# A change to a kernel

A Trainium2 kernel in raw Bass. Each change is traced through the code before it is run; then its result is given, and at the end why.

## The inputs

From the reference program:

~~~python
kernel_name = 'mk_recurrent_d1_jaxref_r8_3ea9d3'
~~~

The reference program's inputs, by name, type and shape:

~~~text
L0_attn_x: float32 [4, 512, 128]
L0_attn_Wq: float32 [8, 128, 128]
L0_attn_Wk: float32 [8, 128, 128]
L0_attn_Wv: float32 [8, 128, 128]
L0_ffn_ln_g: float32 [128]
L0_ffn_ln_b: float32 [128]
L0_ffn_w_qkv: float32 [3072, 128]
L0_ffn_w_lo: float32 [128, 1024]
L0_ffn_rt_q: float32 [2, 128]
L0_ffn_rt_kv: float32 [2, 128]
L0_ffn_qnorm_g: float32 [2, 128]
L0_ffn_cnorm_g: float32 [2, 128]
L0_ffn_null_kv: float32 [2, 2, 16, 1, 64]
L0_ffn_w_q: float32 [2, 1024, 128]
L0_ffn_w_kv: float32 [2, 2048, 128]
L0_ffn_w_out: float32 [2, 128, 1024]
~~~

## The kernel

This version passes the check below. Parts that the changes do not touch are left out, as marked.

~~~python
from contextlib import ExitStack
import numpy as np
import concourse.bass as bass
from concourse import mybir
P = 128
B, N, D = 4, 512, 128
BLK = N // P
NB = B * BLK
HA = 8
DH = 64
H = 16
PAIRS = H // 2
W = 64
NW = N // W
ON_ACT = (3, 4)
WQ = NW - 1
G = 2
NQ, NKV = 32, 128
# ... lines 19 to 25 stand in the diff
TAKEN = -3.0e38
EPS = [max(4.0 * 0.7**i, 0.03) for i in range(NITER + 1)]
LOWEST = -87.33655
SCALE = DH**-0.5
UNITS = 4
# ... lines 31 to 35 left out
def kv_row(w, g, b):
    return (w - KV_W0) * G * B + g * B + b
def q_row(w, g, b):
    return w * G * B + g * B + b
def shape_constants():
    f = np.float32
    c = {}
    c["ident"] = np.eye(P, dtype=f)
    i = np.arange(P)
# ... lines 45 to 47 left out
    cos, sin = np.cos(ang).astype(f), np.sin(ang).astype(f)
    c["cos"] = np.tile(cos.T, (P // (DH // 2), 1))
    c["sin"] = np.tile(sin.T, (P // (DH // 2), 1))
    q, odd = np.arange(P)[:, None] % W, np.arange(P)[:, None] // W == 1
    col = np.arange(BLK * P)[None, :]
    k, i, late = col % W, col // P, col % P // W == 1
    own = late == odd
    see = np.where(own, k <= q, k >= q) & ~(~odd & late & (i == 0))
    c["window"] = np.where(see, 0.0, NEG).astype(f)
    rmask = np.zeros((P, CTX), f)
    rinvk = np.ones((P, 1), f)
    half = np.zeros((P, 3), f)
    for g in range(G):
        for b in range(B):
            for w in range(KV_W0, WQ):
                rmask[kv_row(w, g, b), W * (w + 1):] = NEG
                rinvk[kv_row(w, g, b)] = 1.0 / (NKV * 9.0 / 8.0)
            for w in range(WQ):
                r = Q_AT + q_row(w, g, b)
                rmask[r, W:] = NEG
                rinvk[r] = 1.0 / (NQ * 9.0 / 8.0)
                odd = (w + 1) % 2
                half[r] = [NQ * odd, 1 - odd, odd]
# ... lines 71 to 82 stand in the diff
        def sb(name, shape, dt=F32):
            return ctx.enter_context(nc.sbuf_tensor(name, shape, dt))
        def sem(name):
            return ctx.enter_context(nc.semaphore(name))
        x = sb("x", [P, NB, D])
        xhat = sb("xhat", [P, NB, D])
        G2 = sb("G2", [P, G * H, D])
        W2C = sb("W2C", [P, G * H, D])
        sT = sb("sT", [P, B, N])
        loc = sb("loc", [P, B, N])
        ident = sb("ident", [P, P])
        identb = sb("identb", [P, P], BF16)
        causal = sb("causal", [P, P])
        zerob = sb("zerob", [P, N], BF16)
        cos = sb("cos", [P, N])
        sin = sb("sin", [P, N])
        windowf = sb("windowf", [P, BLK * P])
        windowb = sb("windowb", [P, BLK * P], BF16)
        windowx = sb("windowx", [P, BLK * P], BF16)
        rmask = sb("rmask", [P, CTX])
# ... lines 103 to 109 stand in the diff
        lnb = sb("lnb", [P, 1])
        qg = sb("qg", [P, G])
        nkv = sb("nkv", [P, 2, G, PAIRS])
# ... lines 113 to 120 left out
        RS = sb("RS", [P, CTX])
        RU = sb("RU", [P, CTX])
        RE = sb("RE", [P, CTX])
        rsmax = sb("rsmax", [P, 1])
        rm = sb("rm", [P, 1])
        rna = sb("rna", [P, 1])
        rsum = sb("rsum", [P, 1])
# ... lines 128 to 135 stand in the diff
        rcnt = sb("rcnt", [P, BLK, B])
        EARLY = 14848
        early = sb("early", [P, EARLY])
        STAGE = 13824
        stage = sb("stage", [P, STAGE])
        def part(region, at, shape):
            size = int(np.prod(shape))
            names = "abcdef"[:len(shape)]
            v = region[:, at:at + size]
            if len(shape) == 1:
                return v, at + size
            spec = f"p ({' '.join(names)}) -> p {' '.join(names)}"
            return v.rearrange(spec, **{n: s for n, s in zip(names, shape)}), at + size
        o = 0
        xnT, o = part(early, o, [B, N])
        xlnT, o = part(early, o, [B, N])
# ... lines 152 to 169 left out
        before_routed = o
        nkb, o = part(stage, o, [G, PAIRS, H])
        nvb, o = part(stage, o, [G, PAIRS, H])
        routed_weights = o
# ... lines 174 to 176 left out
        co, o = part(stage, o, [G * PAIRS, D])
        assert o <= STAGE, o
# ... lines 179 to 184 left out
        yT, o = part(stage, o, [2, N])
        vN, o = part(stage, o, [2, BLK, D])
        simA, o = part(stage, o, [2, 3, N])
        assert o <= before_routed, o
        end_of_a = o
        o = 0
        pB, o = part(stage, o, [2, NW, P])
        pTB, o = part(stage, o, [NW, P])
        vS, o = part(stage, o, [2, BLK, P])
        vB, o = part(stage, o, [2, BLK, P])
        assert o <= before_routed, o
# ... lines 196 to 201 stand in the diff
        assert o <= EARLY, o
        nmB = sb("nmB", [P, 2, NW])
        rsB = sb("rsB", [P, 2, NW])
# ... lines 205 to 208 left out
        U, o = part(early, o, [WQ, H, NQ])
        assert o <= dead_in_b - PAIRS * D, o
        OHQ, o = part(early, dead_in_b, [NB, P])
        assert o <= after_b, o
        axC, o = part(early, after_b, [H, WQ, NQ])
        pTC, o = part(early, o, [2, 4 * P])
        assert o <= EARLY, o
        o = 0
        oT, o = part(stage, o, [B, BLK, G, W])
        OHS, o = part(stage, o, [2, BLK, P])
# ... lines 219 to 232 stand in the diff
        pnC = sb("pnC", [P, WQ * 4])
        rsC = sb("rsC", [P, 3, 4])
        riC = sb("riC", [P, WQ * 4])
        pnall = sb("pnall", [P, WQ * 4])
        pn16 = sb("pn16", [P, WQ * 4, 4])
        pnT = sb("pnT", [H, WQ * NQ])
        ps = ctx.enter_context(nc.psum_tensor("ps", [P, 8, N], F32))
# ... lines 240 to 254 left out
        s_xhat = sem("s_xhat")
# ... lines 256 to 260 left out
        w_in = sem("w_in")
# ... lines 262 to 276 left out
        codes = sem("codes")
        qk_out = sem("qk_out")
        roped = sem("roped")
# ... lines 280 to 295 left out
        loc_in = sem("loc_in")
# ... lines 297 to 300 left out
        qsel_in = sem("qsel_in")
        oT_zero = sem("oT_zero")
        u_out = sem("u_out")
        u_act = sem("u_act")
# ... lines 305 to 312 stand in the diff
        csim_out = sem("csim_out")
        cmax_in = sem("cmax_in")
        cexp_in = sem("cexp_in")
# ... lines 316 to 318 left out
        cax_out = sem("cax_out")
# ... lines 320 to 334 left out
        def at_least(eng, s, n):
            if not isinstance(n, int) or n > 0:
                eng.wait_ge(s, n)
# ... lines 338 to 349 left out
        LAST = (G - 1, B - 1, G * B - 1)
# ... lines 351 to 355 left out
        STEP_HEADS = NITER // UNITS
        NU = B * PAIRS
        NG = NU // 2
# ... lines 359 to 361 left out
        W_NULL, W_W2C = 2 * UNITS, 2 * UNITS + 1
        @block.sync
        def _(sp):
            xv = dram["x"].rearrange("b (k p) d -> p (b k) d", p=P)
            for b in range(B):
                sp.dma_start(x[:, b * BLK:(b + 1) * BLK, :], xv[:, b * BLK:(b + 1) * BLK, :]).then_inc(s_x[b], 16)
            sp.dma_start(aq[:], dram["Wq"].rearrange("h e d -> e h d")).then_inc(s_wa, 16)
            sp.dma_start(ak[:], dram["Wk"].rearrange("h e d -> e h d")).then_inc(s_wa, 16)
            sp.dma_start(ident[:], dram["ident"]).then_inc(s_ident, 16)
            sp.dma_start(bv, dram["bv"]).then_inc(s_wb, 16)
            sp.dma_start(bo, dram["bo"]).then_inc(s_wb, 16)
            sp.dma_start(rtq[:], dram["rt_q"]).then_inc(s_const, 16)
            sp.dma_start(rtk[:], dram["rt_kv"]).then_inc(s_const, 16)
            sp.dma_start(lng[:], dram["ln_g"]).then_inc(s_const, 16)
            sp.dma_start(lnb[:], dram["ln_b"]).then_inc(s_const, 16)
# ... lines 377 to 389 stand in the diff
                    for h in range(2):
                        at, to = W * a + DH // 2 * h, DH * h + DH // 2 * f
                        sp.dma_start(qkT[to:to + DH // 2, j % 2, qk, a, :],
                                     rot[at:at + DH // 2, qk, f, :]).then_inc(qk_placed[qk][a], 16)
            for j in range(NG):
                if j >= 2:
                    for h in range(2):
                        sp.wait_ge(sim_out[h], 4 * (j - 1))
# ... lines 398 to 400 left out
            for b in range(B):
                sp.wait_ge(res_in, b + 1)
                sp.dma_start(ov[:, b * BLK:(b + 1) * BLK, :], res[:, b * BLK:(b + 1) * BLK, :]).then_inc(s_out, 16)
            sp.wait_ge(s_out, 16 * B)
        @block.gpsimd
        def _(pool):
# ... lines 407 to 414 left out
            for w in range(KV_W0, WQ):
                for g in range(G):
                    at = kv_row(w, g, 0)
# ... lines 418 to 420 left out
            for w in range(WQ):
                for g in range(G):
                    at = w * B * Q_ROWS + q_row(w, g, 0)
                    last = pool.tensor_copy(flat[:, at:at + (B - 1) * (Q_ROWS + 1) + 1:Q_ROWS + 1],
                                            rtq[:, g:g + 1].broadcast_to([P, B]))
            pool.drain()
            pool.tensor_copy(identb[:], ident[:]).then_inc(s_rt, 1)
            for i, t in enumerate((nkb, nvb)):
                for hf in range(2):
                    rows = slice(hf * DH, (hf + 1) * DH)
                    pool.drain()
                    for g in range(G):
                        flat = t[rows, g].rearrange("p a b -> p (a b)")
                        last = pool.tensor_copy(flat[:, hf::H + 2], nkv[rows, i, g, :])
            last.then_inc(s_null, 1)
            pool.drain()
            pool.memset(zerob[:], 0.0)
            pool.tensor_copy(windowb[:], windowf[:]).then_inc(s_bf, 1)
            pool.wait_ge(prep_in, J_GA + 2)
            def head(h):
                at_least(pool, y_out, 4 * h)
                pool.tensor_copy(gscr[:], GA[:, h, :]).then_inc(g_loaded, 1)
# ... lines 443 to 452 left out
            def add(s):
                k, qk = s % 2, s % 2
                pool.wait_ge(sT_in, 2 if s == 0 else B)
                pool.wait_ge(roped, s + 1)
# ... lines 457 to 459 left out
                for f in range(2):
# ... lines 461 to 464 left out
                    pool.tensor_tensor(to, a, b, (ALU.subtract, ALU.add)[f]).then_inc(rot_in, 1)
# ... lines 466 to 473 left out
            def pick_columns(b):
                if b == 0:
                    pool.wait_ge(qcode_in, 1)
                for j in range(BLK):
                    for g in range(G):
                        r = g * B + b
# ... lines 480 to 485 stand in the diff
            pool.memset(vS[W:P, :, 0, :], 0.0).then_inc(vS_zero, 1)
            pool.drain()
            add(1)
# ... lines 489 to 494 stand in the diff
                if u + 4 < NU:
# ... lines 496 to 519 stand in the diff
                pool.wait_ge(ft_in, 3 * b + 3)
                pool.tensor_tensor(sN[:, b % 2].rearrange("p j n -> p (j n)"),
                                   sN[:, b % 2].rearrange("p j n -> p (j n)"),
                                   yN[:, b % 2].rearrange("p j n -> p (j n)"), ALU.mult).then_inc(sy_ready, 1)
        @block.tensor
        def _(pe):
            def bank(i, n=1):
                return ps[:, i] if n == 1 else ps[:, i:i + n]
            def job(k):
                at_least(pe, prep_in, k - 3)
                return bank(4 + k % 4)
            def product(to, j, lhs, rhs):
                for k in range(4):
                    h = 8 * (j // 2) + 2 * k + j % 2
                    rows = slice(DH * (h % 2), DH * (h % 2 + 1))
                    t = pe.matmul(to[:, k * D:(k + 1) * D], lhs[rows, h // 2, :], rhs[rows, h // 2, :],
# ... lines 536 to 583 left out
            def a_y(h, b, jobs=0):
# ... lines 585 to 587 left out
                if jobs:
                    pe.wait_ge(w_in, min(jobs, W_W2C + W2C_IN_A))
# ... lines 590 to 637 left out
            def score_weights(job, prior):
# ... lines 639 to 642 left out
                for k in range(4):
                    for j, i in ((job, 7), (job + 1, 3)):
                        h = 8 * (j // 2) + 2 * k + j % 2
                        rows = slice(DH * (h % 2), DH * (h % 2 + 1))
# ... lines 647 to 652 left out
            def b_project(s):
                j, qk = divmod(s, 2)
                b, p = divmod(2 * j, PAIRS)
                if s > 0:
                    pe.wait_ge(roped, s)
# ... lines 658 to 662 left out
            def head(h, first, last):
                for b in range(UNITS):
                    nh, nb = (h, b + 1) if b < UNITS - 1 else (h + 1, 0)
                    more = not (last and b == UNITS - 1)
                    at = W_W2C + 2 * b
                    jobs = (at, at + 1) if last and 2 * b < W2C_IN_A else ()
                    ready = (0, 4, 6, 8)[b] if first else 0
                    a_scores(h, b, 0)
                    if b > 0:
                        a_sums(h, b - 1, 2)
                    elif not first:
                        a_sums(h - 1, UNITS - 1, 2)
                    if last and b > 0:
                        close(b - 1)
                    if not more:
                        pe.wait_ge(s_wq, 1)
                        pe.wait_ge(sT_in, 2)
                        b_project(0)
                    if more:
                        a_y(nh, nb, ready if first else at if last and b > 0 else W_NULL + 1)
                    a_scores(h, b, 1)
                    if more and (jobs or first):
                        a_v(nh, nb)
                    if first and b == B - 1:
                        clear_sums(b)
                    a_sums(h, b, 0)
                    if first:
                        if b == 0:
                            score_weights(0, prior=4 * h + b + 2)
                    elif jobs and more:
                        weights(jobs[0], prior=4 * h + b + 2)
                    elif more:
                        a_v(nh, nb)
                    a_scores(h, b, 2)
                    a_sums(h, b, 1)
                    if jobs and more:
                        weights(jobs[1], prior=4 * h + b + 2)
                    if first and b < UNITS - 1:
                        score_weights(2 * b + 2, prior=4 * h + b + 2)
                    if first and b == UNITS - 1:
                        weights(W_NULL, prior=4 * h + b + 2)
            sweep(pe, HA, head)
            b_project(1)
# ... lines 706 to 717 stand in the diff
                pe.transpose(ps[:, 5, 0:Q_ROWS], qhalf[rows, :], ident[rows, rows]).then_inc(code_out, 1)
            def b_values(u):
                b, p = divmod(u, PAIRS)
                if u == 0:
                    pe.wait_ge(sT_in, UNITS - 1)
# ... lines 723 to 728 left out
            def b_scores(u):
                if u > 0:
                    pe.wait_ge(exp_in, 2 * u)
                for h, odd in ((0, 0), (1, 1), (0, 1), (1, 0)):
                    rows = slice(DH * h, DH * (h + 1))
                    pe.matmul(ps[W * odd:W * (odd + 1), 4 + h, :], identb[rows, rows],
                              (windowb if odd == h else windowx)[rows, :], start=True, stop=True)
# ... lines 736 to 740 left out
                for i in range(BLK):
                    for h, odd in ((0, 0), (1, 1), (0, 1), (1, 0)):
                        rows = slice(DH * h, DH * (h + 1))
# ... lines 744 to 753 left out
            def b_turn_probs(u):
                pe.wait_ge(vB_in, min(u + 2, NU))
# ... lines 756 to 762 left out
            def b_mix(u):
# ... lines 764 to 767 left out
                for i in range(BLK):
                    for odd in range(2):
                        w = 2 * i + odd
                        for h in range(2):
                            rows = slice(DH * h, DH * (h + 1))
# ... lines 773 to 776 left out
            def b_out(u):
                b, p = divmod(u, PAIRS)
                if p == 0 and b > 0:
                    pe.wait_ge(loc_in, b)
                pe.wait_ge(ax_in, u + 1)
                pe.matmul(bank(7), bo[:, p, :], axB[:, u % 2, :], start=(p == 0), stop=(p == PAIRS - 1)).then_inc(out_done, 1)
            def pick_queries(b):
                pe.wait_ge(ohq_in, b + 1)
                if b < 2:
                    pe.wait_ge(roped, NU)
                else:
                    pe.wait_ge(qsel_in, b - 1)
# ... lines 789 to 792 left out
            def late_weights(n):
                for j in (n, n + 1):
                    pe.wait_ge(w_in, W_W2C + max(j - 1, W2C_IN_A))
                    product(bank(6 + j % 2), j, cv, co).then_inc(w_out, 1)
            pe.wait_ge(v_in, UNITS * HA)
# ... lines 798 to 806 left out
            pe.wait_ge(w_in, W_W2C + 8)
            pe.wait_ge(vS_zero, 1)
            pe.wait_ge(s_swapped, 2)
            for u in range(NU):
# ... lines 811 to 817 left out
                if u + 1 < NU:
                    b_values(u + 1)
                if u + 4 < NU:
                    b_project(u + 4)
                elif u + 2 >= NU:
                    at = 2 * (u + 2 - NU)
                    pick_queries(at)
# ... lines 825 to 844 stand in the diff
                elif s == 0:
                    at_least(pe, cout_in, it - 1)
                for i in range(2):
                    t = pe.matmul(ps[:, s % 2, i * WQ * NQ:(i + 1) * WQ * NQ], G2[:, g * H + 2 * s + i, :],
                                  qsel[:, g, bass.ds(b, 1), NQ:].rearrange("p o n -> p (o n)"),
                                  start=True, stop=True)
                t.then_inc(u_out, 1)
            def nulls():
                for g in range(G):
                    for b in range(B):
                        for hf in range(2):
                            n = min(P, (WQ - 4 * hf) * NQ)
                            at = (g * B * 2 + b * 2 + hf) * H
                            t = pe.matmul(ps[0:n, 5, at:at + H], qsel[:, g, b, NQ + hf * P:NQ + hf * P + n], NK[:, g, :],
                                          start=True, stop=True)
                t.then_inc(null_out, 1)
            def scores(it, w):
                k, n = max(w - 1, 0), (W if w == 0 else P)
                pe.wait_ge(xt_in, it * 6 + k + 1)
# ... lines 864 to 881 left out
            def mix(it, w):
                n = W if w == 0 else P
                pe.wait_ge(cpT_in, it * WQ + w + 1)
                at_least(pe, cax_in, it * WQ + w)
                pe.matmul(ps[:, 2, :], XN[0:n, max(w - 1, 0), :], pTC[0:n, w % 2, :],
                          start=True, stop=True).then_inc(cax_out, 1)
            def null_probs(it):
                pe.wait_ge(pn16_in, it + 1)
                for w in range(WQ):
                    t = pe.matmul(ps[0:H, 1, 256 + w * NQ:256 + (w + 1) * NQ],
                                  pn16[:, 4 * w:4 * w + 4, :].rearrange("p a b -> p (a b)"), fold[:],
                                  start=True, stop=True)
                t.then_inc(pnT_out, 1)
            def project(g, it, part):
                if part == 0:
                    pe.wait_ge(cax_in, it * WQ + WQ)
                for h in range(part * H // 2, (part + 1) * H // 2):
                    pe.matmul(ps[:, 0, 0:WQ * NQ], W2C[:, g * H + h, :],
                              axC[:, h].rearrange("p w q -> p (w q)"), start=(h == 0), stop=False)
                if part == 1:
                    pe.wait_ge(pnT_in, it + 1)
                    pe.matmul(ps[:, 0, 0:WQ * NQ], NV[:, g, :], pnT[:], start=False, stop=True).then_inc(cout_out, 1)
# ... lines 904 to 910 stand in the diff
                expand(g, b, it, 0)
                expand(g, b, it, 1)
                if before:
# ... lines 914 to 916 left out
                turn(it, 0)
                expand(g, b, it, 2)
                if before:
                    mix(pit, 4)
                expand(g, b, it, 3)
                if before:
                    turn_probs(pit, 6)
                else:
# ... lines 925 to 931 stand in the diff
                turn(it, 1)
                expand(g, b, it, 6)
                expand(g, b, it, 7)
                if before:
# ... lines 936 to 942 stand in the diff
                if before:
                    project(pg, pit, 0)
                else:
                    pe.wait_ge(loc_in, B)
                scores(it, 2)
                if before:
                    null_probs(pit)
                turn_probs(it, 0)
# ... lines 951 to 958 stand in the diff
                    turn_probs(it, w + 1)
                    mix(it, w)
            sequences(pe, sequence)
            def turn_back(b, early=True, late=True):
                at_least(pe, ft_in, 3 * b)
                if early:
                    for j in range(BLK):
                        to = slice(j * P, (j + 1) * P)
                        t = pe.transpose(ps[:, 4, to], OHQ[:, b * BLK + j, :], ident[:])
                    t.then_inc(ft_out, 1)
                    for j in range(BLK):
                        to = slice(j * P, (j + 1) * P)
                        t = pe.transpose(ps[:, 7, to], sT[:, b, to], ident[:])
                    t.then_inc(ft_out, 1)
                if late:
                    for j in range(BLK):
                        to = slice(j * P, (j + 1) * P)
                        t = pe.transpose(ps[:, 6, to], oT[:, b, j].rearrange("p g s -> p (g s)"), ident[:])
# ... lines 977 to 985 left out
            g, _, it = LAST
# ... lines 987 to 1005 left out
        def _(act):
# ... lines 1007 to 1014 left out
            def evacuate(j0, n, to):
                for j in range(n):
                    act.activation(to[:, 4 * j:4 * j + 4, :], job(j0 + j).rearrange("p (a b) -> p a b", b=D),
                                   ACT.Copy).then_inc(prep_in, 1)
            def by_half(to, j):
                at = 8 * (j // 2) + j % 2
# ... lines 1021 to 1028 left out
            for b in range(B):
                act.activation(xnT[:, b, :], job(J_XNT + b), ACT.Copy).then_inc(prep_in, 1)
# ... lines 1031 to 1035 left out
            def descend(i, first=False):
# ... lines 1037 to 1041 left out
                act.activation(rln[:], rsum[:], ACT.Ln, scale=rinvk[:, 0:1]).then_inc(r_l, 1)
            def a_y(h, b):
                act.wait_ge(y_out, 4 * h + b + 1)
                act.activation(yT[:, b % 2, :], ps[:, 7, :], ACT.Copy).then_inc(y_in, 1)
            def a_relu(h, b, s):
                act.wait_ge(sc_out, 3 * (4 * h + b) + s + 1)
                n = (N, 2 * P)[s - 1]
                act.activation(simA[:, b % 2, s, 0:n], ps[:, 4 + s, 0:n], ACT.Relu,
                               scale=1.0 / N).then_inc(relu_in, 1)
            def weights(job, at=7):
# ... lines 1052 to 1061 left out
                t.then_inc(w_in, 1)
            a_y(0, 0)
            def head(h, first=False, last=False, steps=False, jobs=None):
                for b in range(UNITS):
                    if not (last and b == UNITS - 1):
                        a_y(*((h, b + 1) if b < UNITS - 1 else (h + 1, 0)))
                    busy = jobs is not None and not (last and 2 * b >= W2C_IN_A)
                    a_relu(h, b, 1)
                    if first and b == 0:
                        weights(0)
                        weights(1, 3)
                    elif busy and not first:
                        weights(jobs + 2 * b)
                    a_relu(h, b, 2)
                    if steps:
                        descend(4 * h + b, first=(first and b == 0))
                    if first and b < UNITS - 1:
                        weights(2 * b + 2)
                        weights(2 * b + 3, 3)
                    elif busy and not first:
                        weights(jobs + 2 * b + 1)
                if jobs == 0:
                    weights(W_NULL)
# ... lines 1085 to 1090 left out
            def b_exp(u, h):
# ... lines 1092 to 1094 left out
                for i in range(BLK):
                    at = BLK * h + i
# ... lines 1097 to 1099 left out
            def b_probs(u):
                for h in range(2):
                    act.wait_ge(pT_out, 2 * u + h + 1)
                    act.activation(pTB[:, BLK * h:BLK * (h + 1)], ps[:, 2 + h].rearrange("p (i n) -> p i n", n=P),
                                   ACT.Copy).then_inc(pT_in, 1)
            def b_mixed(u):
# ... lines 1106 to 1108 left out
                act.activation(axB[:, u % 2, :], ps[:, 6, :], ACT.Copy).then_inc(ax_in, 1)
            def b_valued(u):
                act.wait_ge(vB_out, u + 1)
                act.activation(vB[:, u % 2], ps[:, 2, :].rearrange("p (k d) -> p k d", d=P), ACT.Copy).then_inc(vB_in, 1)
            def b_local(b):
                act.wait_ge(out_done, PAIRS * (b + 1))
                act.activation(loc[:, b, :], ps[:, 7, :], ACT.Copy).then_inc(loc_in, 1)
            act.preload_act_table_set("exp_and_others")
            b_valued(0)
            for j in range(W2C_IN_A, 8):
                weights(W_W2C + j, 6 + j % 2)
            for u in range(NU):
# ... lines 1121 to 1125 left out
                    b_mixed(u - 1)
                if u + 1 < NU:
                    b_valued(u + 1)
# ... lines 1129 to 1140 stand in the diff
                               ps[:, 0, 0:2 * WQ * NQ].rearrange("p (h w q) -> p h w q", h=2, q=NQ),
                               ACT.Copy, scale=cgs[:, g:g + 1]).then_inc(u_act, 1)
            def probs(it, w):
# ... lines 1144 to 1149 left out
            def probs_turned(it, w):
                n = W if w == 0 else P
                act.wait_ge(cpT_out, it * WQ + w + 1)
                at_least(act, cax_out, it * WQ + w - 1)
                act.activation(pTC[0:n, w % 2, :], ps[0:n, 3, :], ACT.Copy).then_inc(cpT_in, 1)
            def mixed(it, w):
                act.wait_ge(cax_out, it * WQ + w + 1)
                act.activation(axC[:, :, w, :], ps[:, 2, :].rearrange("p (h q) -> p h q", q=NQ),
                               ACT.Copy).then_inc(cax_in, 1)
            def projected(g, b, it):
                act.wait_ge(cout_out, it + 1)
                act.activation(oT[:, bass.ds(b, 1), 0, g, NQ:].rearrange("p o s -> p (o s)"), ps[:, 0, 0:NQ], ACT.Copy)
                act.activation(oT[:, bass.ds(b, 1), 1:, g, :].rearrange("p o j s -> p (o j) s"),
                               ps[:, 0, NQ:WQ * NQ].rearrange("p (j s) -> p j s", s=W),
                               ACT.Copy).then_inc(cout_in, 1)
# ... lines 1165 to 1171 stand in the diff
                turned(it, 0)
                expanded(g, it, 2)
                if before:
                    mixed(before[2], 4)
# ... lines 1176 to 1182 stand in the diff
                expanded(g, it, 6)
                if before:
# ... lines 1185 to 1191 stand in the diff
                probs(it, 2)
                if before:
                    projected(*before)
# ... lines 1195 to 1202 stand in the diff
                        turned(it, w + 3)
                    if w + 1 in ON_ACT:
                        probs_turned(it, w + 1)
                    probs(it, w + 3)
            sequences(act, sequence)
            def turned_back(b, parts=(0, 1, 2)):
                for i in parts:
                    t, k = ((OHS, 4), (sN, 7), (oN, 6))[i]
                    act.wait_ge(ft_out, 3 * b + i + 1)
                    if i == 0:
                        at_least(act, fin_out, b - 1)
                    if i == 1:
                        at_least(act, res_in, b - 1)
                    act.activation(t[:, b % 2], ps[:, k, :].rearrange("p (j n) -> p j n", j=BLK),
                                   ACT.Copy).then_inc(ft_in, 1)
            def exps(b):
                act.wait_ge(y_ready, b + 1)
                at_least(act, res_in, b - 1)
                act.activation(eN[:, b % 2], yN[:, b % 2], ACT.Tanh).then_inc(e_ready, 1)
# ... lines 1222 to 1238 left out
        def _(dve):
# ... lines 1240 to 1257 left out
            dve.tensor_scalar(var3[:, 0, :], mv[:, :, 1], 1e-5, None, ALU.add).then_inc(s_var, 1)
# ... lines 1259 to 1270 left out
            dve.tensor_scalar(var3[:, 2, :], tmp3[:, 0, :], 1e-24 / D, 2.0**40, ALU.max, ALU.mult).then_inc(s_var, 1)
# ... lines 1272 to 1279 left out
            t.then_inc(s_xhat, 1)
# ... lines 1281 to 1283 left out
            qrows = slice(Q_AT, Q_AT + Q_ROWS)
# ... lines 1285 to 1297 left out
            def descend(i):
# ... lines 1299 to 1301 left out
                dve.tensor_scalar(RU[:], RS[:], rna[:, 0:1], rm[:, 0:1], ALU.min, ALU.subtract).then_inc(r_u, 1)
            def pick(rows, n):
                dve.max(rm8[rows, :], RU[rows, 0:n])
                dve.drain()
                dve.match_replace(RU[rows, 0:n], rm8[rows, :], RU[rows, 0:n], TAKEN)
                dve.drain()
# ... lines 1308 to 1310 left out
            def a_diag(h, b):
                dve.wait_ge(sc_out, 3 * (4 * h + b) + 1)
                blocks = lambda t: t.rearrange("p (m n) -> p m n", n=P)
                dve.scalar_tensor_tensor(out=blocks(simA[:, b % 2, 0, :]), in0=blocks(ps[:, 4, :]), scalar=0.0,
                                         in1=causal[:].unsqueeze(1).broadcast_to([P, BLK, P]),
                                         op0=ALU.max, op1=ALU.mult).then_inc(diag_in, 1)
            a_v(0, 0)
            for to in range(2):
                dve.tensor_copy(windowx[W * to:W * (to + 1), :],
                                windowf[W * (1 - to):W * (2 - to), :]).then_inc(s_swapped, 1)
            def exponents():
                new_bound(NITER - 1)
                dve.tensor_scalar(RU[:], RS[:], rna[:, 0:1], 0.0, ALU.subtract, ALU.min)
                dve.drain()
# ... lines 1325 to 1372 stand in the diff
                if s >= 2:
                    dve.wait_ge(rot_in, 2 * (s - 1))
                for to, table in ((rc, cos), (rs, sin)):
                    t = dve.tensor_tensor(to[:, k], ps[:, 0:2], table[:].unsqueeze(1).broadcast_to([P, 2, N]), ALU.mult)
                t.then_inc(roped, 1)
            dve.wait_ge(w_in, W_NULL + 1)
            b_rope(0)
            b_rope(1)
# ... lines 1381 to 1390 stand in the diff
            dve.drain()
            gb = G * B
            dve.tensor_copy(qcode[:, 0, :], qrow_t[:, 0:gb])
            odd_even = qrow_t[:, gb:].rearrange("p (j o r) -> p j o r", o=2, r=gb)
            dve.tensor_tensor(qcode[:, 1:, :], odd_even[:, :, 0, :], odd_even[:, :, 1, :], ALU.add)
# ... lines 1396 to 1398 left out
            dve.tensor_tensor(rcnt[:], rcount[:, :, 0:B], rcount[:, :, B:], ALU.add)
            dve.drain()
            dve.tensor_scalar(rcnt[:], rcnt[:], 1.0, 2.0, ALU.add, ALU.mult)
# ... lines 1402 to 1408 left out
            def b_norm(u, h):
                at = slice(BLK * h, BLK * (h + 1))
# ... lines 1411 to 1413 left out
                dve.tensor_tensor(pB[:, u % 2, at], pB[:, u % 2, at],
                                  riB[:, at].unsqueeze(2).broadcast_to([P, BLK, P]), ALU.mult).then_inc(norm_in, 1)
            dve.wait_ge(pv_done, B)
            def picked(b):
# ... lines 1418 to 1420 left out
                dve.tensor_copy(qsel[:, :, b, :].rearrange("p g (j s) -> p g j s", s=W),
                                ps[:, b % 2, :].rearrange("p (j g s) -> p g j s", g=G, s=W)).then_inc(qsel_in, 1)
            b_rope(3)
            for u in range(NU):
# ... lines 1425 to 1429 left out
                elif u + 2 >= NU:
                    at = 2 * (u + 2 - NU)
# ... lines 1432 to 1434 left out
            def expanded(g, it, s):
                dve.wait_ge(u_out, it * 8 + s + 1)
                dve.tensor_scalar(U[:, :, 2 * s:2 * s + 2, :].rearrange("p w h q -> p h w q"),
                                  ps[:, 1, 0:2 * WQ * NQ].rearrange("p (h w q) -> p h w q", h=2, q=NQ),
                                  cgs[:, g:g + 1], None, ALU.mult).then_inc(u_dve, 1)
            def null_logits():
                dve.wait_ge(null_out, 1)
                for wi in range(4):
                    for h4 in range(4):
                        pick = 1 if wi < WQ - 4 else 2
# ... lines 1445 to 1461 left out
            def norms(it, w):
                n, k = (W if w == 0 else P), w % 3
                dve.wait_ge(cexp_in, it * WQ + w + 1)
                at = slice(4 * w, 4 * w + 4)
# ... lines 1466 to 1469 left out
                dve.tensor_tensor(pC[:, k, :, 0:n], pC[:, k, :, 0:n],
                                  riC[:, at].unsqueeze(2).broadcast_to([P, 4, n]), ALU.mult).then_inc(cnorm_in, 1)
# ... lines 1472 to 1476 left out
            def spread_null(it):
# ... lines 1478 to 1481 left out
                dve.tensor_tensor(pn16[:], pnall[:].unsqueeze(2).broadcast_to([P, WQ * 4, 4]),
                                  own[:, 0:4].unsqueeze(1).broadcast_to([P, WQ * 4, 4]),
                                  ALU.mult).then_inc(pn16_in, 1)
            def null_turned(it):
                dve.wait_ge(pnT_out, it + 1)
                dve.tensor_copy(pnT[:], ps[0:H, 1, 256:256 + WQ * NQ]).then_inc(pnT_in, 1)
# ... lines 1488 to 1520 left out
            def mean(b):
                dve.wait_ge(fin_out, b + 1)
                at_least(dve, sy_ready, b - 1)
                dve.tensor_tensor(yN[:, b % 2], ps[:, 5, :].rearrange("p (j n) -> p j n", j=BLK),
                                  rcnt[:, :, b:b + 1].broadcast_to([P, BLK, D]), ALU.mult).then_inc(y_ready, 1)
            mean(0)
            null_turned(it)
            for b in range(B):
# ... lines 1529 to 1535 left out
                dve.tensor_tensor(res[:, b * BLK:(b + 1) * BLK, :], eN[:, k], x[:, b * BLK:(b + 1) * BLK, :],
                                  ALU.add).then_inc(res_in, 1)
                if b + 2 == B:
                    mean(b + 1)
def kernel(L0_attn_x, L0_attn_Wq, L0_attn_Wk, L0_attn_Wv, L0_ffn_ln_g, L0_ffn_ln_b, L0_ffn_w_qkv, L0_ffn_w_lo,
# ... lines 1541 to 1547 left out
    rows = lambda w: w.reshape(PAIRS, P, D).transpose(1, 0, 2)
# ... lines 1549 to 1571 left out
~~~

## The check

Each version is built for the chip and then run in the instruction-level simulator with its race detector on. The run must end, and the outputs must be finite and agree with the reference within bounds. A version can fail by a data race, a semaphore race, a deadlock, NaN or inf, wrong values, a read of memory that it has not written, or a refusal by the build. The simulator fills memory that was never written with NaN and refuses most reads of bytes that still belong to an earlier tile.

## Change 1, to the kernel above

~~~diff
--- before.py
+++ after.py
@@ -19,7 +19,8 @@
 NITER = 20
 CTX = N - W
 KV_W0 = 2
-KV_ROWS = (WQ - KV_W0) * B * G
+KV_SETS = WQ - KV_W0
+KV_ROWS = KV_SETS * B * G
 Q_ROWS = WQ * B * G
 Q_AT = 64
 NEG = -1.0e30
@@ -71,12 +72,17 @@
     c["rmask"], c["rinvk"], c["half"] = rmask, rinvk, half
     e = np.array(EPS[:NITER], np.float64)
     c["eps"] = np.tile(np.stack([1.0 / e, e]).astype(f)[None], (P, 1, 1))
-    c["iota"] = np.tile(np.arange(1, P + 1, dtype=f), (P, 1))
+    c["iota"] = np.tile(np.arange(1, CTX + 1, dtype=f), (P, 1))
+    c["base"] = np.zeros((P, 1), f)
+    for b in range(B):
+        for g in range(G):
+            for w in range(KV_W0, WQ):
+                c["base"][kv_row(w, g, b)] = b * N - 1
     h4, qq = np.arange(P) // NQ, np.arange(P) % NQ
     c["own"] = (h4[:, None] == np.arange(H)[None, :] % 4).astype(f)
     c["fold"] = (qq[:, None] == np.arange(NQ)[None, :]).astype(f)
     return c
-CONSTS = ["ident", "causal", "cos", "sin", "window", "rmask", "rinvk", "half", "eps", "iota", "own", "fold"]
+CONSTS = ["ident", "causal", "cos", "sin", "window", "rmask", "rinvk", "half", "eps", "iota", "base", "own", "fold"]
 def build(nc, dram, out):
     ctx = ExitStack()
     with ctx:
@@ -103,7 +109,8 @@
         rinvk = sb("rinvk", [P, 1])
         half = sb("half", [P, 3])
         eps = sb("eps", [P, 2, NITER])
-        iota = sb("iota", [P, P])
+        iota = sb("iota", [P, CTX])
+        base = sb("base", [P, 1])
         own = sb("own", [P, H])
         fold = sb("fold", [P, NQ])
         lng = sb("lng", [P, 1])
@@ -128,8 +135,8 @@
         rln = sb("rln", [P, 1])
         rm8 = sb("rm8", [P, 8])
         qhalf = sb("qhalf", [P, P])
-        kvcode = sb("kvcode", [P, 4, KV_ROWS])
-        kvcol = sb("kvcol", [P, 2, 4])
+        chosen = sb("chosen", [P, KV_ROWS], mybir.dt.uint32)
+        xrows = nc.dram_tensor("xrows", (B * N, D), F32, kind="Internal").ap()
         qrow_t = sb("qrow_t", [P, Q_ROWS])
         qcode = sb("qcode", [P, BLK, G * B])
         rcount = sb("rcount", [P, BLK, G * B])
@@ -196,6 +203,7 @@
         o = routed_weights
         rc, o = part(stage, o, [2, 2, N])
         rs, o = part(stage, o, [2, 2, N])
+        end_of_rope = o - B * KV_SETS * D
         axB, o = part(stage, STAGE - 2 * N, [2, N])
         rot, o = part(early, 0, [2, 2, N])
         qkT, o = part(early, after_b, [2, 2, 2, N])
@@ -219,14 +227,14 @@
         oN, o = part(stage, o, [2, BLK, D])
         sN, o = part(stage, o, [2, BLK, D])
         assert o <= routed_weights, o
-        o = routed_weights
+        o = before_routed
+        XT, o = part(stage, o, [2, P])
         XN, o = part(stage, o, [6, D])
-        XT, o = part(stage, o, [2, P])
-        OH, o = part(stage, o, [2, 4, P])
-        yN, o = part(stage, o, [2, BLK, D])
-        eN, o = part(stage, o, [2, BLK, D])
         res, o = part(stage, o, [NB, D])
+        XF, o = part(stage, end_of_rope, [G * B, KV_SETS, D])
+        yN, o = part(stage, end_of_rope + G * B * KV_SETS * D, [2, BLK, D])
         assert o <= STAGE, o
+        eN, _ = part(stage, end_of_rope + (G * B * KV_SETS - 2 * BLK) * D, [2, BLK, D])
         nsC = sb("nsC", [P, G, B, WQ + 1, 4])
         nmC = sb("nmC", [P, 3, 4])
         dnC = sb("dnC", [P, 3, 4])
@@ -305,8 +313,9 @@
         u_dve = sem("u_dve")
         null_out = sem("null_out")
         null_in = sem("null_in")
-        oh_in = sem("oh_in")
-        gx_out = sem("gx_out")
+        s_rows = sem("s_rows")
+        chosen_in = sem("chosen_in")
+        gathered = [sem("gathered_0"), sem("gathered_1")]
         xn_in = sem("xn_in")
         xt_out = sem("xt_out")
         xt_in = sem("xt_in")
@@ -377,13 +386,15 @@
             sp.dma_start(qg[:], dram["qg"]).then_inc(s_const, 16)
             sp.dma_start(cg[:], dram["cg"]).then_inc(s_const, 16)
             sp.dma_start(nkv[:], dram["null"]).then_inc(s_const, 16)
-            tiles = [causal, cos, sin, windowf, rmask, rinvk, half, eps, iota, own, fold]
+            tiles = [causal, cos, sin, windowf, rmask, rinvk, half, eps, iota, base, own, fold]
             for name, t in zip(CONSTS[1:], tiles):
                 sp.dma_start(t[:], dram[name]).then_inc(s_const, 16)
             sp.dma_start(wvT, dram["WvT"]).then_inc(s_wv, 16)
             for t, name in ((cq, "cq"), (ck, "ck"), (cv, "cv"), (co, "co")):
                 sp.dma_start(t, dram[name]).then_inc(s_wc, 16)
             sp.dma_start(wqk_in.rearrange("p a k h f d -> p a (k h f d)"), dram["wqk"]).then_inc(s_wqk, 16)
+            sp.wait_ge(s_xhat, 1)
+            sp.dma_start(xrows.rearrange("(c p) d -> p c d", p=P), xhat[:]).then_inc(s_rows, 16)
             def place(j, qk, a):
                 sp.wait_ge(rot_in, 2 * (2 * j + qk + 1))
                 for f in range(2):
@@ -480,6 +491,10 @@
                         t = pool.tensor_scalar(OHQ[:, b * BLK + j, g * W:(g + 1) * W], iota[:, 0:W],
                                                qcode[:, j, r:r + 1], None, ALU.is_equal)
                 t.then_inc(ohq_in, 1)
+            def gather(g, b, k):
+                at = kv_row(k + 1, g, b)
+                pool.indirect_dma_start(XF[:, (1 - g) * B + b, k - 1, :], None, xrows,
+                                        bass.IndirectOffsetOnAxis(ap=chosen[:, at:at + 1], axis=0)).then_inc(gathered[g], 16)
             add(0)
             pool.drain()
             pool.wait_ge(pv_done, B)
@@ -489,6 +504,8 @@
             shifted(0)
             add(2)
             add(3)
+            pool.wait_ge(s_rows, 16)
+            pool.wait_ge(w_in, W_W2C + 8)
             for u in range(NU):
                 if u + 1 < NU:
                     shifted(u + 1)
@@ -496,24 +513,29 @@
                     add(u + 4)
                 if u < B:
                     pick_columns(u)
-            pool.wait_ge(qsel_in, B)
-            def onehots(g, b, it, k):
-                at_least(pool, gx_out, it * 6 + k - 1)
-                col = (k + 1 - KV_W0) * G * B + g * B
-                pool.tensor_copy(kvcol[:, k % 2, :].unsqueeze(2), kvcode[:, :, bass.ds(b + col, 1)])
-                pool.drain()
-                for c in range((k + 3) // 2):
-                    t = pool.tensor_scalar(OH[:, k % 2, c, :], iota[:], kvcol[:, k % 2, c:c + 1],
-                                           None, ALU.is_equal)
-                t.then_inc(oh_in, 1)
+                if u == 0:
+                    pool.wait_ge(chosen_in, 1)
+                if u < B * KV_SETS:
+                    gather(0, u // KV_SETS, 1 + u % KV_SETS)
+                if u + 4 >= NU:
+                    if u + 4 == NU:
+                        pool.drain()
+                    for k in range(KV_SETS):
+                        gather(1, u + 4 - NU, 1 + k)
+            def fetch(g, b, it, k):
+                at_least(pool, cax_out, (it - 1) * WQ + k + 2)
+                rows = (xhat[:, bass.ds(b * BLK, 1), :] if k == 0 else
+                        XF[:, bass.ds(b + (1 - g) * B, 1), k - 1, :])
+                pool.tensor_copy(XN[:, k, :], rows.rearrange("p o d -> p (o d)")).then_inc(xn_in, 1)
             def sequence(g, b, it, before):
-                onehots(g, b, it, 1)
-                onehots(g, b, it, 2)
-                for k in range(3, 6):
-                    onehots(g, b, it, k)
-                    if k == 3 and not before:
-                        pool.wait_ge(loc_in, B)
-                        pool.memset(oT[:], 0.0).then_inc(oT_zero, 1)
+                if isinstance(b, int):
+                    pool.wait_ge(gathered[g], 16 * B * KV_SETS)
+                for k in range(KV_SETS + 1):
+                    fetch(g, b, it, k)
+                if not before:
+                    pool.wait_ge(loc_in, B)
+                    pool.memset(oT[:], 0.0).then_inc(oT_zero, 1)
+            pool.wait_ge(roped, NU)
             sequences(pool, sequence)
             for b in range(B):
                 pool.wait_ge(y_ready, b + 1)
@@ -706,12 +728,9 @@
             a_sums(HA - 1, UNITS - 1, 2)
             close(UNITS - 1)
             def code_columns():
-                pe.wait_ge(codes, 1)
+                pe.wait_ge(codes, 2)
                 pe.wait_ge(w_in, W_NULL + 1)
-                for c in range(4):
-                    n = min(P, CTX - c * P)
-                    pe.transpose(ps[0:n, 4, c * KV_ROWS:(c + 1) * KV_ROWS], RE[0:KV_ROWS, c * P:c * P + n],
-                                 ident[0:KV_ROWS, 0:KV_ROWS])
+                pe.transpose(ps[:, 4, 0:KV_ROWS], RE[0:KV_ROWS, 0:NKV], ident[0:KV_ROWS, 0:KV_ROWS])
                 rows = slice(Q_AT, Q_AT + Q_ROWS)
                 for g in range(G):
                     pe.transpose(ps[:, 5, W + g * H:W + (g + 1) * H], NKT[:, g, :], ident[0:H, 0:H])
@@ -825,20 +844,10 @@
                     pick_queries(at + 1)
             end = NU - 1
             pe.wait_ge(exp_in, 2 * NU)
-            def gather(b, it, k):
+            def turn(it, k):
                 at_least(pe, xt_in, it * 6 + k)
-                if k > 0:
-                    at_least(pe, oh_in, it * 5 + k)
-                n = 1 if k == 0 else (k + 3) // 2
-                for c in range(n):
-                    onehot = ident[:] if k == 0 else OH[:, k % 2, c, :]
-                    t = pe.matmul(ps[:, 4, 0:D], onehot,
-                                  xhat[:, bass.ds(b * BLK + c, 1), :].rearrange("p o d -> p (o d)"),
-                                  start=(c == 0), stop=(c == n - 1))
-                t.then_inc(gx_out, 1)
-            def turn(it, k):
                 at_least(pe, xn_in, it * 6 + k + 1)
-                pe.transpose(ps[:, 4, P:2 * P], XN[:, k, :], ident[:]).then_inc(xt_out, 1)
+                pe.transpose(ps[:, 4, 0:P], XN[:, k, :], ident[:]).then_inc(xt_out, 1)
             def expand(g, b, it, s):
                 if s > 1:
                     at_least(pe, (u_act, u_dve)[s % 2], it * 4 + s // 2)
@@ -904,7 +913,6 @@
             def sequence(g, b, it, before):
                 if before:
                     pg, _, pit = before
-                gather(b, it, 0)
                 if not before:
                     pe.wait_ge(qsel_in, B)
                     nulls()
@@ -925,7 +933,6 @@
                     b_out(end - 1)
                     b_mix(end)
                 expand(g, b, it, 4)
-                gather(b, it, 1)
                 if before:
                     mix(pit, 5)
                 expand(g, b, it, 5)
@@ -936,7 +943,6 @@
                     mix(pit, 6)
                 else:
                     b_out(end)
-                gather(b, it, 2)
                 scores(it, 0)
                 scores(it, 1)
                 turn(it, 2)
@@ -951,8 +957,6 @@
                 if before:
                     project(pg, pit, 1)
                 for w in range(WQ - 3):
-                    if w + 3 <= 5:
-                        gather(b, it, w + 3)
                     scores(it, w + 3)
                     if w + 3 <= 5:
                         turn(it, w + 3)
@@ -1129,12 +1133,9 @@
                 if u > 1 and u % PAIRS == 1:
                     b_local(u // PAIRS - 1)
             end = NU - 1
-            def gathered(it, k):
-                act.wait_ge(gx_out, it * 6 + k + 1)
-                act.activation(XN[:, k, :], ps[:, 4, 0:D], ACT.Copy).then_inc(xn_in, 1)
             def turned(it, k):
                 act.wait_ge(xt_out, it * 6 + k + 1)
-                act.activation(XT[:, k % 2, :], ps[:, 4, P:2 * P], ACT.Copy).then_inc(xt_in, 1)
+                act.activation(XT[:, k % 2, :], ps[:, 4, 0:P], ACT.Copy).then_inc(xt_in, 1)
             def expanded(g, it, s):
                 act.wait_ge(u_out, it * 8 + s + 1)
                 act.activation(U[:, :, 2 * s:2 * s + 2, :].rearrange("p w h q -> p h w q"),
@@ -1165,7 +1166,6 @@
             def sequence(g, b, it, before):
                 if before:
                     mixed(before[2], 3)
-                gathered(it, 0)
                 expanded(g, it, 0)
                 if not before:
                     b_probs(end)
@@ -1176,7 +1176,6 @@
                 else:
                     b_mixed(end)
                 expanded(g, it, 4)
-                gathered(it, 1)
                 if before:
                     mixed(before[2], 5)
                 turned(it, 1)
@@ -1185,7 +1184,6 @@
                     mixed(before[2], 6)
                 else:
                     b_local(B - 1)
-                gathered(it, 2)
                 probs(it, 0)
                 turned(it, 2)
                 probs(it, 1)
@@ -1195,8 +1193,6 @@
                 else:
                     act.wait_ge(oT_zero, 1)
                 for w in range(WQ - 3):
-                    if w + 3 <= 5:
-                        gathered(it, w + 3)
                     if w > 0:
                         mixed(it, w - 1)
                     if w + 3 <= 5:
@@ -1325,48 +1321,66 @@
                 dve.tensor_scalar(RU[:], RU[:], 1.0 / EPS[NITER], LOWEST, ALU.mult, ALU.max)
                 dve.drain()
             def number():
-                dve.tensor_scalar(RS[:], RU[:], TAKEN / 2, None, ALU.is_lt)
-                dve.drain()
-                dve.memset(RU[:], 1.0)
-                dve.drain()
-                dve.tensor_tensor_scan(RE[:], RU[:], RS[:], 0.0, ALU.mult, ALU.add)
-                dve.drain()
-                dve.scalar_tensor_tensor(out=RE[:], in0=RE[:], scalar=half[:, 0:1], in1=RS[:], op0=ALU.add, op1=ALU.mult)
+                dve.scalar_tensor_tensor(out=RS[kvrows, :], in0=RU[kvrows, :], scalar=TAKEN / 2, in1=iota[kvrows, :],
+                                         op0=ALU.is_lt, op1=ALU.mult)
+                dve.tensor_scalar(RS[qrows, 0:W], RU[qrows, 0:W], TAKEN / 2, None, ALU.is_lt)
+                dve.drain()
+                dve.memset(RU[qrows, 0:W], 1.0)
+                dve.drain()
+                dve.tensor_tensor_scan(RE[qrows, 0:W], RU[qrows, 0:W], RS[qrows, 0:W], 0.0, ALU.mult, ALU.add)
+                dve.drain()
+                dve.scalar_tensor_tensor(out=RE[qrows, 0:W], in0=RE[qrows, 0:W], scalar=half[qrows, 0:1],
+                                         in1=RS[qrows, 0:W], op0=ALU.add, op1=ALU.mult)
                 dve.drain()
                 for i in range(2):
                     t = dve.tensor_scalar(qhalf[qrows, i * W:(i + 1) * W], RE[qrows, 0:W], half[qrows, i + 1:i + 2],
                                           None, ALU.mult)
                 t.then_inc(codes, 1)
+            def position(i):
+                eight = slice(8 * i, 8 * i + 8)
+                dve.max(RE[kvrows, eight], RS[kvrows, :])
+                dve.drain()
+                dve.match_replace(RS[kvrows, :], RE[kvrows, eight], RS[kvrows, :], 0.0)
+                dve.drain()
+            def choose(slot):
+                if slot < NKV // 8:
+                    pick(kvrows, CTX)
+                elif slot == NKV // 8:
+                    number()
+                elif 0 <= slot - FIRST_POSITION < NKV // 8:
+                    position(slot - FIRST_POSITION)
+                elif slot == FIRST_POSITION + NKV // 8:
+                    dve.tensor_scalar(RE[kvrows, 0:NKV], RE[kvrows, 0:NKV], base[kvrows, 0:1], None,
+                                      ALU.add).then_inc(codes, 1)
             def sums(b):
                 dve.wait_ge(pv_done, b + 1)
                 dve.tensor_tensor(sT[:, b, :], ps[:, b, :], xnT[:, b, :], ALU.add).then_inc(sT_in, 1)
-            PICK_UNITS = (HA - 1 - STEP_HEADS) * UNITS
-            assert NKV // 8 == 2 * PICK_UNITS
-            def head(h, first=False, steps=False, picks=False, last=False):
+            kvrows = slice(0, KV_ROWS)
+            FIRST_POSITION = 3 * (NKV // 8 // 3 + 1)
+            def head(h, first=False, steps=False, late=None, last=False):
                 for b in range(UNITS):
                     a_diag(h, b)
-                    if picks:
-                        pick(slice(0, KV_ROWS), CTX)
+                    if late is not None:
+                        choose(3 * (late * UNITS + b))
+                        choose(3 * (late * UNITS + b) + 1)
                     if not (last and b == UNITS - 1):
                         a_v(*((h, b + 1) if b < UNITS - 1 else (h + 1, 0)))
                     if steps and not (first and b == 0):
                         descend(4 * h + b)
-                    if picks:
-                        pick(slice(0, KV_ROWS), CTX)
-                        if b % (UNITS * PICK_UNITS // (NQ // 8) // UNITS) == 0:
+                    if late is not None:
+                        choose(3 * (late * UNITS + b) + 2)
+                        if late == 0:
                             pick(qrows, W)
-                    if last:
-                        if b == 0:
-                            number()
-                        else:
-                            sums(b - 1)
+                    if last and b > 0:
+                        sums(b - 1)
             head(0, first=True, steps=True)
             with dve.Fori(1, STEP_HEADS) as h:
                 head(h, steps=True)
             exponents()
-            with dve.Fori(STEP_HEADS, HA - 1) as h:
-                head(h, picks=True)
-            head(HA - 1, last=True)
+            head(STEP_HEADS, late=0)
+            head(STEP_HEADS + 1, late=1)
+            assert STEP_HEADS + 2 == HA - 1 and NQ // 8 == UNITS
+            head(HA - 1, late=2, last=True)
             def b_rope(s):
                 k = s % 2
                 dve.wait_ge(qk_out, s + 1)
@@ -1381,10 +1395,7 @@
             sums(UNITS - 1)
             b_rope(2)
             dve.wait_ge(code_out, 1)
-            dve.memset(kvcode[:, 3], 0.0)
-            dve.drain()
-            dve.tensor_copy(kvcode[:, 0:3, :], ps[:, 4, 0:3 * KV_ROWS].rearrange("p (c r) -> p c r", c=3))
-            dve.tensor_copy(kvcode[0:W, 3, :], ps[0:W, 4, 3 * KV_ROWS:4 * KV_ROWS])
+            dve.tensor_copy(chosen[:], ps[:, 4, 0:KV_ROWS]).then_inc(chosen_in, 1)
             dve.tensor_copy(qrow_t[:], ps[:, 5, 0:Q_ROWS])
             for g in range(G):
                 dve.tensor_scalar(NK[:, g, :], ps[:, 5, W + g * H:W + (g + 1) * H], qg[:, g:g + 1], None, ALU.mult)
~~~

### Trace

1. Hunks in order.
   - KV_SETS = 5, KV_ROWS = 5*4*2 = 40.
   - `iota` widens to 448 columns. New `base` holds b*512-1 per kv row.
   - `kvcode` and `kvcol` give way to `chosen` (uint32, [128,40]) and DRAM `xrows`.
   - `end_of_rope` is added, and stage is re-laid: XT, XN, res, XF, yN, eN.
   - Semaphores `oh_in`, `gx_out` become `s_rows`, `chosen_in`, `gathered[0..1]`.
   - SP stores xhat to `xrows`.
   - Pool: indirect gathers, `fetch` into XN, no one-hots.
   - PE: one code transpose, `codes` 2; `gather` gone; `turn` on bank 4, columns 0:P.
   - ACT: `gathered` gone.
   - DVE: `number` split, `position`/`choose`, late heads unrolled, and `chosen` written.

2. Is the slot schedule complete? STEP_HEADS = 20//4 = 5, so heads 5, 6, 7 run with late 0, 1, 2, giving slots 0..35. Slots 0..15 pick 16*8 = 128. Slot 16 (late 1, b 1) calls `number`. FIRST_POSITION = 3*(5+1) = 18, so slot 17 gives -1 and does nothing, 18..33 run `position(0..15)`, 34 adds `base`, 35 does nothing. The q picks run four times under `late == 0`, 4*8 = 32 = NQ, all before slot 16. `codes` reaches 1 at slot 16 and 2 at slot 34, and `pe.wait_ge(codes, 2)` needs both.

3. Are the numbers right? RS on kv rows becomes taken * iota: 128 distinct values in 1..448, zeros elsewhere. Each `position` takes the eight largest and replaces them by 0.0, so 16 rounds empty it. RE is descending where the old code was ascending. All 128 entries of a set enter one softmax and one mix, so the reversal permutes keys and values together. Set 0, where window 0 uses only the first 64 rows, is copied directly in token order. Value + b*512-1 is b*512 + position, and `"(c p) d -> p c d"` puts xhat[p,c] at row c*128+p, with c = b*4+block. Indices agree and stay within 0..2047. `gather` for k uses kv_row(k+1), w = 2..6, the same column as the old `col`.

4. DVE hazards: `pick` and `position` end in `dve.drain()`; the first RS write in `number` is followed by drains before slot 18; slot 34 follows the drain of slot 33. The Trainium skill warns that same-engine read-after-write is unsafe unordered; each dependent pair here has a drain. Inputs RU and iota both start at partition 0; q-row operands all start at 64. PSUM is read by one operand only.

5. `chosen`: the transpose of RE[0:40,0:128] fills ps[:,4,0:40] on all 128 partitions. `code_out` sits on a later PE instruction, and PE matmuls complete in program order by the Trainium skill. The fp32-to-uint32 copy holds whole numbers below 2048. Pool waits `chosen_in` 1 in trip 0 before its first gather.

6. `xrows`: SP waits `s_xhat` 1, stores, and Pool waits `s_rows` 16 before any gather. SP queued the input and constant loads earlier, so this wait does not starve DVE of them. How xhat is finished lies in left-out lines.

7. Stage layout, in elements. The B-phase tiles pB, pTB, vS, vB need 2048+3*1024 = 5120 at or below before_routed. Call routed R = before_routed+512. rc is R..R+2048, rs ends at R+4096, end_of_rope = R+1536. XF is R+1536..R+6656; yN ends at R+7680, checked by the assert. Indices 0..3 (g=1) cover R+1536..R+4096; 4..7 (g=0) cover R+4096..R+6656.

8. Can the g=0 gathers land on live weights? They start in B trip 0, in the region of the routed weights. `pool.wait_ge(w_in, W_W2C + 8)` means all eight W2C products were evacuated. R ≤ 6144 by the assert on yN. axB starts at 12800; with R = 5632 XF ends at 12288, and even R = 6144 gives exactly 12800. No overlap.

9. Can the g=1 gathers hit rope buffers? The last `add(u + 4)` is at u=27, s=31, and waits `roped` 32. At u=28 `pool.drain()` retires Pool's reads of rc and rs, then the gathers issue. b = u-28 runs 0..3. Closed.

10. Counts: g=0 issues at u=0..19, g=1 four times five; each is 20 DMAs, 320, equal to `16 * B * KV_SETS`. Sharing one semaphore is harmless because the wait takes the full total. The wait runs only for integer b. The first g=1 sequence has `before` with g=0 while later ones have g=1, and `W2C[:, g * H + h, :]` indexes by a Python value, so that sequence cannot share a loop body with the rest; the loop driver itself is left out.

11. XN reuse: `fetch` waits cax_out ≥ (it-1)*7+k+2, the mix of window k+1 in the previous iteration, last reader of XN[k]. For it=0 the largest is -7+7 = 0, no wait. For it=1, k=0 needs 2, k=5 needs 7. PE reaches turn(it,2) after mix(pit,6), so turns 3..5 have their fetches free. No cycle. XN covers part of rc and nvb: reads of both ended by steps 8 and 9. XT sits on nkb, whose null products preceded the same w_in count. sN ends at 2048+3*1024 = 5120, below XT.

12. Removed waits: `qsel_in` on Pool guarded nothing Pool still writes; PE keeps its own. The memset of oT still waits loc_in 4, and comes after all six unblocked fetches, so ACT can reach b_local. ACT's XT slots: turn(it,2) follows scores 0 and 1 on PE; turn(it,3) follows scores 2 and 3. Bank 4 is reused by turn only after `xt_in`.

13. End phase: res (R-512+1024.. R+2560) overlaps g=1 XF, and eN overlaps the last g=0 entries. Both are written after y_ready, which follows fin_out and hence PE's turns, which have waited `xn_in` for the last fetch. yN over axB likewise follows fin_out.

14. Other places. Does the added w_in wait hold Pool forever? PE waits for the same count before its own B loop, after add(3) needs nothing further from Pool's loop. SBUF grows by about 1280+4+160-672 bytes, near 0.8 KiB; the total cannot be formed. The `s_const` count that must now include `base` is in left-out lines.

15. The riskiest access is the g=1 gather over rc and rs; the drain at u=28 after `add(31)` closes it. The remaining doubt is in left-out counts and space. The forecast is a pass.

Verdict before the run: it passes the check (chance of passing: 77 in 100).

### Result

The version passed the check. It also gave the right result on a Trainium2 chip.

## Why change 1 passed

A near version deadlocked:

~~~text
DeadlockException: Deadlock detected!
simulate(): machine quiescent with 42 timeline(s) still parked — deadlock:
  core 0 I-1063: parked on SemWait { wait: SyncWait { sync_type: semaphore, id: 163, ant_name: Some("loc_in"), wait_mode: sem_ge_imm, wait_value: Some(4), wait_reg: None }, receive_overhead_ns: 35 }
  core 0 I-4009: parked on SemWait { wait: SyncWait { sync_type: semaphore, id: 179, ant_name: Some("xn_in"), wait_mode: sem_ge_imm, wait_value: Some(1), wait_reg: None }, receive_overhead_ns: 29 }
[cut]
~~~

From that version to this one:

~~~diff
--- before.py
+++ after.py
@@ -523,6 +523,4 @@
                     for k in range(KV_SETS):
                         gather(1, u + 4 - NU, 1 + k)
-            pool.wait_ge(loc_in, B)
-            pool.memset(oT[:], 0.0).then_inc(oT_zero, 1)
             def fetch(g, b, it, k):
                 at_least(pool, cax_out, (it - 1) * WQ + k + 2)
@@ -535,4 +533,7 @@
                 for k in range(KV_SETS + 1):
                     fetch(g, b, it, k)
+                if not before:
+                    pool.wait_ge(loc_in, B)
+                    pool.memset(oT[:], 0.0).then_inc(oT_zero, 1)
             pool.wait_ge(roped, NU)
             sequences(pool, sequence)
~~~

The likeliest break was the first `turn(it, 0)` on PE. It waits `at_least(pe, xn_in, it * 6 + k + 1)`, which is 1 at it = 0, k = 0, and in this version only Pool's `fetch` raises `xn_in`. PE issues that turn before `b_out(end)`, the 32nd increment of `out_done`. ACT's `b_local(B - 1)` waits `PAIRS * (b + 1)` = 32 before it raises `loc_in` to 4. `turn(it, 1)`, which needs `xn_in` at 2, also stands before `b_out(end)`. So Pool must copy sets 0 and 1 before it waits for `loc_in`.

The passing version does so: the loop over `fetch(g, b, it, k)` precedes `pool.wait_ge(loc_in, B)` and the `oT` memset. For it = 0 no fetch waits on `cax_out`, since the largest target is -7 + 7 = 0.

The near version placed that wait ahead of every fetch. Its message shows one instruction parked on `loc_in` at 4 (I-1063, likely Pool) and one on `xn_in` at 1 (I-4009, likely PE's first turn). This closes the cycle Pool, PE, ACT, Pool.

In the kernel before the change, set 0 came from PE with `ident[:]` and ACT's `gathered(it, 0)`, so Pool was not needed there.

The deciding rule comes from the code's own waits and each engine's program order; the message confirms it.

The trace in hindsight. Step 12 decided it: the memset "comes after all six unblocked fetches, so ACT can reach b_local", with step 11's zero wait targets for it = 0 behind it. The near version's deadlock confirms that this order matters, though step 15 named the g=1 gather over `rc` and `rs` as the riskiest access; no run of a version without that drain is shown. Left-out lines carried part of step 6 (how `xhat` is finished), step 10 (the driver `sequences`, whose sharing of loop bodies is a deduction), step 13 (PE's tail, which places `fin_out` against the final mixes; what `eN` and `res` need is that the last fetches have read XF) and step 14 (the `s_const` count and the SBUF total). The pass settles the count and the space, and shows no race in this run."}

To carry over. When a copy that another engine waits for moves onto a queue that also holds a wait for the end of the previous phase, follow that phase's last increment back through each engine's program order and check that the copy does not stand behind the wait.
